# A change to a kernel

A Trainium2 kernel in raw Bass. Each change is traced through the code before it is run; then its result is given, and at the end why.

## The inputs

From the reference program:

~~~python
kernel_name = 'mk_seq_postln_d1_jaxref_r8_52e850'
~~~

The reference program's inputs, by name, type and shape:

~~~text
L0_attn_hidden: float32 [2, 1024, 128]
L0_attn_norm1_w: float32 [128]
L0_attn_norm2_w: float32 [128]
L0_attn_g_wq: float32 [128, 128]
L0_attn_g_kv_down: float32 [128, 32]
L0_attn_g_k_up: float32 [32, 32]
L0_attn_g_v_up: float32 [32, 32]
L0_attn_g_wo: float32 [128, 128]
L0_attn_l_wq: float32 [128, 128]
L0_attn_l_wk: float32 [128, 32]
L0_attn_l_wv: float32 [128, 32]
L0_attn_l_wo: float32 [128, 128]
L0_ffn_W1: float32 [512, 128]
L0_ffn_b1: float32 [512]
L0_ffn_W2: float32 [128, 512]
L0_ffn_b2: float32 [128]
~~~

## The kernel

This version passes the check below. Parts that the changes do not touch are left out, as marked.

~~~python
from contextlib import ExitStack
import numpy as np
import concourse.bass as bass
from concourse import mybir
BATCH, SEQ, D = 2, 1024, 128
HEADS, KV_HEADS, HD, LATENT, WIN = 16, 4, 8, 32, 32
GROUP = HEADS // KV_HEADS
FF = 4 * D
P = 128
TILES = BATCH * SEQ // P
KT = SEQ // P
CT = 4
CHUNK = CT * P
CHUNKS = TILES // CT
UNITS = BATCH * KV_HEADS
QW, KVW = HEADS * HD, KV_HEADS * HD
QKW = QW + KVW
QKH = HEADS + KV_HEADS
PARTS = 3
ROWS3 = PARTS * HD
STACK = PARTS * ROWS3
BANK = 512
SCALE = float(1.0 / np.sqrt(np.float32(HD)))
BASES = (1000000.0, 10000.0)
EPS_RMS, EPS_LN, EPS_Q = 1e-6, 1e-5, 1e-5
MASKED = -1e30
def score_fills():
    fills = []
    for qc in range(SEQ // CHUNK):
        lo = qc * CHUNK
        first = lo // P
        for kt in range(first + 1):
            fills += [[(h, kt, lo, CHUNK)] for h in range(GROUP)]
        fills += [[(h, first + 1, lo + P, CHUNK - P), (h, first + 3, lo + 3 * P, P)] for h in range(GROUP)]
        fills += [[(h, first + 2, lo + 2 * P, 2 * P), (h + 1, first + 2, lo + 2 * P, 2 * P)]
                  for h in range(0, GROUP, 2)]
    return fills
FILLS = score_fills()
PER_STEP = 3
STEPS = len(FILLS) // PER_STEP
FILLS_QC0 = 10
assert len(FILLS) == STEPS * PER_STEP
RING = 4
def value_groups():
    groups, found = {}, {}
    for f, fill in enumerate(FILLS):
        at = 0
        for h, kt, q0, w in fill:
            found.setdefault((f >= FILLS_QC0, kt), []).append((h, kt, q0, w, f, at))
            at += w
    for (qc, kt), pieces in found.items():
        step = min(max(p[4] for p in pieces) // PER_STEP + 1, STEPS - 1)
        groups.setdefault(step, []).append((int(qc), pieces))
    return groups
GROUPS = value_groups()
# ... lines 56 to 59 left out
        for _, pieces in groups:
# ... lines 61 to 70 left out
FREED = slots_freed()
# ... lines 72 to 75 left out
        for _, kt, q0, w in FILLS[PER_STEP * step + n]:
# ... lines 77 to 84 left out
MASKED_STEPS = [s for s in range(STEPS) if diagonal_runs(s)]
LOCAL_STEPS = 2
NEWTON = 3 + 3 * 3
ADDS = {
# ... lines 89 to 98 left out
    def __init__(self, kind, chain=None, **more):
        self.kind, self.chain, self.counts = kind, chain, {}
        self.step = more.get("step")
        self.unit = more.get("unit")
        self.qc = more.get("qc")
        self.bank = more.get("bank", chain.bank if chain else None)
        if chain:
            chain.items[kind] = self
class Chain:
    def __init__(self, what, bank, batch, half, copies):
        self.what, self.bank, self.batch, self.copies = what, bank, batch, copies
        self.half = half
        self.items = {}
def count_up(plan, so_far, times):
    per, seen = {}, {}
    for item in plan:
        for key, n in ADDS.get(item.kind, {}).items():
            per[item.bank, key] = per.get((item.bank, key), 0) + n
    for item in plan:
        for key, n in ADDS.get(item.kind, {}).items():
            at = (item.bank, key)
            seen[at] = seen.get(at, 0) + n
            item.counts[key] = (so_far.get(at, 0), per[at] if times > 1 else 0, seen[at])
    for at, n in per.items():
        so_far[at] = so_far.get(at, 0) + times * n
def place(stages, chain):
    return [(at, Item(kind, chain)) for at, kind in stages]
def merged(*placed):
    return [item for _, item in sorted((x for p in placed for x in p), key=lambda x: x[0])]
def make_plans():
# ... lines 129 to 132 left out
    last = ["O", "W", "Z", "X", "H0", "H1", "H2", "H3", "Y"]
    def staggered(kinds, chain, first, apart=1.0):
        return place([(first + apart * n, k) for n, k in enumerate(kinds)], chain)
# ... lines 136 to 138 left out
    def global_body(chain, stages):
        steps = [(float(n), Item("att", step=n % STEPS, unit=n // STEPS)) for n in range(2 * STEPS)]
        done = [(u * STEPS + s, u, qc) for u in range(2) for qc, s in enumerate((LAST_QC0, STEPS - 1))]
        outs = [(at + 0.1, Item("evac", unit=u, qc=qc)) for at, u, qc in done]
        toks = [(min(at + 2, 2 * STEPS - 1) + 0.2, Item("tok", unit=u, qc=qc, bank=7)) for at, u, qc in done]
        return merged(steps, outs, toks, place(stages, chain))
    chain = Chain("global", 7, 1, None, "dve")
# ... lines 146 to 148 left out
    chain = Chain("local", 7, 0, None, "dve")
# ... lines 150 to 152 left out
    count_up(plans["B"], so_far, 2)
    def local_steps(first, places):
        return [(at, Item("local", step=first + n)) for n, at in enumerate(places)]
    chains = [Chain("local", 6 + n, 1, n, "act") for n in range(2)]
# ... lines 157 to 168 left out
PLANS = make_plans()
def build(nc, hidden, norm1_w, norm2_w, g_wq, g_kv_down, g_k_up, g_v_up, g_wo,
          l_wq, l_wk, l_wv, l_wo, w1, b1, w2, b2, rope_tab, out):
    F32, BF16, I32 = mybir.dt.float32, mybir.dt.bfloat16, mybir.dt.int32
    ACT, ALU, AX = mybir.ActivationFunctionType, mybir.AluOpType, mybir.AxisListType
    PHASE = {"global": 0, "local": 1}
    ctx = ExitStack()
    with ctx:
        def sb(name, shape, dt=F32):
            return ctx.enter_context(nc.sbuf_tensor(name, shape, dt))
        def sem(name):
            return ctx.enter_context(nc.semaphore(name))
        def per_bank(make):
            return {bank: make(bank) for bank in (6, 7)}
        q_rows = nc.dram_tensor("q_rows", (2, UNITS, ROWS3, GROUP, SEQ), BF16, kind="Internal").ap()
        k_rows = nc.dram_tensor("k_rows", (2, UNITS, ROWS3, SEQ), BF16, kind="Internal").ap()
# ... lines 185 to 188 left out
        v_prev = sb("v_prev", [P, TILES, KVW])
        q_parts = sb("q_parts", [GROUP * ROWS3, UNITS, SEQ], BF16)
        k_parts = sb("k_parts", [KV_HEADS * ROWS3, BATCH, SEQ], BF16)
        ident = sb("ident", [P, P])
        ident_bf = sb("ident_bf", [P, P], BF16)
        ones = sb("ones", [P, P])
        band = sb("band", [P, 2, 2, GROUP * WIN], BF16)
        rope = sb("rope", [P, KT, 2, 2 * HD])
        norm_w = [sb("norm_w_global", [P, 1]), sb("norm_w_local", [P, 1])]
        wq_g = sb("wq_g", [P, QW])
        wdown = sb("wdown", [P, LATENT])
        wup = sb("wup", [LATENT, 2 * KVW])
        wqkv_l = sb("wqkv_l", [P, QKW + KVW])
# ... lines 202 to 216 left out
        square = sb("square", [P, CT, QKW])
        rot_b = sb("rot_b", [P, CT // 2, QKW])
        rest = sb("rest", [P, CT, QKW])
        sums, inverse = sb("sums", [P, CT * QKH]), sb("inverse", [P, CT * QKH])
        newton_v, newton_t = sb("newton_v", [P, CT * QKH]), sb("newton_t", [P, CT * QKH])
        stats, moments = sb("stats", [P, CT, 6]), sb("moments", [P, CT, 2])
        qs = [sb(f"qs{i}", [STACK, GROUP, SEQ], BF16) for i in range(2)]
        ks = [sb(f"ks{i}", [STACK, WIN + SEQ], BF16) for i in range(2)]
        wide = sb("wide", [P, RING * PER_STEP, BANK])
        probs = [wide[:, PER_STEP * i:PER_STEP * (i + 1), :] for i in range(RING)]
        probs_l = [wide[:, 2 * i:2 * (i + 1), :] for i in range(2)]
        h_t = {6: wide[:, 4:8, :], 7: wide[:, 8:12, :]}
        vs = [sb(f"vs{i}", [P, KT, 32]) for i in range(2)]
        v_diag = [[sb(f"v_{n}{i}", [P, KT, P]) for i in range(2)] for n in ("own", "before")]
        acc_t = [sb(f"acc_t{i}", [P, BANK]) for i in range(2)]
        sums_inv = sb("sums_inv", [P, CT * GROUP])
        ps = ctx.enter_context(nc.psum_tensor("ps", [P, 8, BANK], F32))
        ACC = 6
# ... lines 235 to 237 left out
        consts = sem("consts")
# ... lines 239 to 241 left out
        read = per_bank(lambda n: sem(f"read{n}"))
# ... lines 243 to 252 left out
        v_ready_g = sem("v_ready_g")
        scored_l, exped_l, weighted_l = sem("scored_l"), sem("exped_l"), sem("weighted_l")
        acc_read_l, out_l = sem("acc_read_l"), sem("out_l")
        inv_l = sem("inv_l")
        v_ready_l = sem("v_ready_l")
        parts_out = [[sem(f"parts_out_{ph}{b}") for b in range(BATCH)] for ph in ("global", "local")]
        stack_in = [sem(f"stack_in{u}") for u in range(2)]
        v_shifted = [sem(f"v_shifted{b}") for b in range(BATCH)]
        stored = sem("stored")
        block = ctx.enter_context(nc.Block())
        LOOPS = {"A": (0, 0), "B": (KV_HEADS, 1)}
        def value(counts, it=0):
            before, per, within = counts
            return it * per + (before + within) if per else before + within
        def tiles(chain, it, first=0, n=CT):
            at = chain.batch * KT + first
            if chain.half is None:
                return bass.ds(it * CT + at, n)
            return slice(at + chain.half * CT, at + chain.half * CT + n)
        def tokens(chain, it):
            return bass.ds(it * CHUNK, CHUNK) if chain.half is None else slice(chain.half * CHUNK, (chain.half + 1) * CHUNK)
        def bank_bf(bank):
            return ps[:, bank, :].bitcast(BF16)
        STACK_DMAS = 1 + PARTS
        OUT_DMAS = 1 + KV_HEADS
        @block.sync
        def _(sp):
            src = hidden.rearrange("b (t p) d -> p (b t) d", p=P)
            def load_x(c):
                sp.dma_start(x0[:, c * CT:(c + 1) * CT, :], src[:, c * CT:(c + 1) * CT, :]).then_inc(x_in[c], 16)
            load_x(0)
            sp.dma_start(norm_w[0][:, :], norm1_w.rearrange("(p a) -> p a", a=1)).then_inc(prep_in, 16)
            sp.dma_start(wdown[:, :], g_kv_down).then_inc(prep_in, 16)
            sp.dma_start(wup[:, 0:KVW], g_k_up).then_inc(prep_in, 16)
            sp.dma_start(wup[:, KVW:2 * KVW], g_v_up).then_inc(prep_in, 16)
            sp.dma_start(wq_g[:, :], g_wq).then_inc(prep_in, 16)
            sp.dma_start(rope[:, :, :, :], rope_tab.rearrange("(t p) h c -> p t h c", p=P)).then_inc(prep_in, 16)
            for c in range(1, CHUNKS):
                load_x(c)
            for dst, s in ((norm_w[1][:, :], norm2_w.rearrange("(p a) -> p a", a=1)),
                           (wo[0][:, :], g_wo), (wo[1][:, :], l_wo), (wqkv_l[:, 0:QW], l_wq),
                           (wqkv_l[:, QW:QKW], l_wk), (wqkv_l[:, QKW:QKW + KVW], l_wv),
                           (b2b[:, :], b2.partition_broadcast(P)),
                           (w1n[:, :, :], w1.rearrange("(a p) d -> p a d", p=P)), (w2n[:, :], w2)):
                sp.dma_start(dst, s).then_inc(rest_in, 16)
            sp.dma_start(b1c[:, :], b1.rearrange("(a p) -> p a", p=P), allow_slow_non_contiguous=True)\
                .then_inc(rest_in, 16)
            def store_parts(chain, it=0):
                out_sem = parts_out[PHASE[chain.what]][chain.batch]
                q_out, k_out = q_rows[PHASE[chain.what]], k_rows[PHASE[chain.what]]
                half = it if chain.half is None else chain.half
                tok = slice(half * CHUNK, (half + 1) * CHUNK)
                unit = chain.batch * KV_HEADS
                sp.wait_ge(read[chain.bank], value(chain.items["K"].counts["use"], it))
                sp.dma_start(k_out[unit:unit + KV_HEADS, :, tok].rearrange("u r n -> (u r) n"),
                             k_parts[:, chain.batch, tok]).then_inc(out_sem, 16)
                for g in range(KV_HEADS):
                    if g % 2 == 0:
                        sp.wait_ge(read[chain.bank], value(chain.items[f"Q{g // 2}"].counts["use"], it))
                    sp.dma_start(q_out[unit + g, :, :, tok].rearrange("r h n -> h r n"),
                                 q_parts[:, unit + g, tok]).then_inc(out_sem, 16)
            def load_stacks(phase, unit):
                u, batch = unit % 2, unit // KV_HEADS
                sp.wait_ge(parts_out[phase][batch], 2 * OUT_DMAS * 16)
                sp.wait_ge(stack_free, phase * UNITS + unit + 1)
                for j in range(PARTS):
                    sp.dma_start(ks[u][j * ROWS3:(j + 1) * ROWS3, WIN:WIN + SEQ],
                                 k_rows[phase, unit, j * HD:(j + 1) * HD, :].unsqueeze(0).broadcast_to([PARTS, HD, SEQ]))\
                        .then_inc(stack_in[u], 16)
                sp.dma_start(qs[u][:, :, :].rearrange("p h n -> p (h n)"),
                             q_rows[phase, unit].rearrange("r h n -> r (h n)").unsqueeze(0)
                             .broadcast_to([PARTS, ROWS3, GROUP * SEQ])).then_inc(stack_in[u], 16)
            def shift_v(b, chains, times):
                for chain in chains:
                    sp.wait_ge(read[chain.bank], value(chain.items["P1"].counts["use"], times - 1))
                ts = slice(b * KT, (b + 1) * KT)
                sp.dma_start(v_prev[WIN:P, ts, :], v_all[0:P - WIN, ts, :]).then_inc(v_shifted[b], 16)
                sp.dma_start(v_prev[0:WIN, b * KT + 1:(b + 1) * KT, :],
                             v_all[P - WIN:P, b * KT:(b + 1) * KT - 1, :]).then_inc(v_shifted[b], 16)
            def chains_of(name):
                return sorted({i.chain for i in PLANS[name] if i.chain}, key=lambda c: c.half or 0)
            def load_all(phase, units):
                for unit in units:
                    load_stacks(phase, unit)
            sp.wait_ge(consts, 1)
            for chain in chains_of("start"):
                store_parts(chain)
            load_all(0, [0, 1, 2])
            store_parts(chains_of("A")[0], 0)
            load_all(0, [3])
            store_parts(chains_of("A")[0], 1)
            load_all(0, [4, 5, 6])
            store_parts(chains_of("B")[0], 0)
            load_all(0, [7])
            store_parts(chains_of("B")[0], 1)
            shift_v(0, chains_of("B"), 2)
            load_all(1, [0, 1, 2, 3])
            for chain in chains_of("C"):
                store_parts(chain)
            shift_v(1, chains_of("C"), 1)
            load_all(1, [4, 5, 6, 7])
            dst = out.rearrange("b (t p) d -> p (b t) d", p=P)
            n = 0
            for name in ("D", "end"):
                for chain in chains_of(name):
                    sp.wait_ge(result[chain.bank], value(chain.items["Y"].counts["y"]))
                    sp.dma_start(dst[:, tiles(chain, 0), :], x1[:, tiles(chain, 0), :]).then_inc(stored, 16)
                    n += 16
            sp.wait_ge(stored, n)
        @block.gpsimd
        def _(pool):
            chained = [0]
            def link(ins):
                chained[0] += 1
                ins.then_inc(pool_c, 1)
                pool.wait_ge(pool_c, chained[0])
            nc.gpsimd.memset(ones[:, :], 1.0)
            nc.gpsimd.memset(ident[:, :], 0.0)
            link(nc.gpsimd.memset(ident_bf[:, :], 0.0))
            for m in (ident, ident_bf):
                last = nc.gpsimd.affine_select(out=m[:, :], in_=m[:, :], compare_op=ALU.not_equal, fill=1.0,
                                               base=0, pattern=[[-1, P]], channel_multiplier=1)
            for i in range(2):
                last = nc.gpsimd.memset(ks[i][:, 0:WIN], 0.0)
                last = nc.gpsimd.memset(vs[i][:, :, :], 1.0)
            last.then_inc(consts, 1)
            def local_constants():
                for i in range(2):
                    for n in range(2):
                        nc.gpsimd.memset(v_diag[n][i][:, :, :], 0.0)
                nc.gpsimd.memset(v_prev[:, :, :], 0.0)
                link(nc.gpsimd.memset(band[:, :, :, :], 0.0))
                for j in range(P // WIN):
                    rows = slice(j * WIN, (j + 1) * WIN)
                    half = band[rows, :, 0, :].rearrange("p t (h q) -> p t h q", h=GROUP)
                    nc.gpsimd.affine_select(out=half, in_=half, compare_op=ALU.is_ge, fill=MASKED, base=0,
                                            pattern=[[0, 2], [0, GROUP], [1, WIN]], channel_multiplier=-1)
                    half = band[rows, :, 1, :].rearrange("p t (h q) -> p t h q", h=GROUP)
                    nc.gpsimd.affine_select(out=half, in_=half, compare_op=ALU.is_gt, fill=MASKED, base=0,
                                            pattern=[[0, 2], [0, GROUP], [-1, WIN]], channel_multiplier=1)
                    for i in range(2):
                        for n in range(2):
                            first = 1 if (n, j) == (1, 0) else 0
                            last = nc.gpsimd.memset(v_diag[n][i][rows, first:, j * WIN + HD:(j + 1) * WIN], 1.0)
                last.then_inc(consts, 1)
                pool.wait_ge(consts, 2)
            def current_outputs(item, it):
                nc.gpsimd.tensor_copy(o_cur[:, :, :], heads_out[:, tiles(item.chain, it), :]).then_inc(o_ready, 1)
            def mask(unit, s):
                pool.wait_ge(exped_g, unit * STEPS + s + 1)
                pool.sem_inc(pool_go, 1)
                for first, n, cols in diagonal_runs(s):
                    for at in cols:
                        blk = probs[s % RING][:, first:first + n, at:at + P]
                        last = nc.gpsimd.affine_select(out=blk, in_=blk, compare_op=ALU.is_ge, fill=0.0, base=0,
                                                       pattern=[[0, n], [1, P]], channel_multiplier=-1)
                last.then_inc(masked_g, 1)
            local_constants()
            for name, (before, batch) in LOOPS.items():
                if name == "B":
                    pool.wait_ge(read[7], value(PLANS["A"][-1].counts["use"], 1))
                with pool.Fori(0, 2) as it:
                    for item in PLANS[name]:
                        if item.kind == "att":
                            unit = it * 2 + (before + item.unit)
                            if item.step == 0:
                                pool.wait_ge(evac_g, unit * 2 + 1)
                                src = v_all[:, batch * KT:(batch + 1) * KT, bass.ds((it * 2 + item.unit) * HD, HD)]
                                nc.gpsimd.tensor_copy(vs[item.unit][:, :, 0:HD], src).then_inc(v_ready_g, 1)
                            if item.step in MASKED_STEPS:
                                mask(unit, item.step)
                        elif item.kind == "ocur":
                            current_outputs(item, it)
            def build_v_diag(unit):
                b, g = unit // KV_HEADS, unit % KV_HEADS
                if unit >= 2:
                    pool.wait_ge(weighted_l, LOCAL_STEPS * (unit - 1))
                if g == 0:
                    pool.wait_ge(v_shifted[b], 32)
                for n, v in ((0, v_all), (1, v_prev)):
                    for j in range(P // WIN):
                        rows = slice(j * WIN, (j + 1) * WIN)
                        last = nc.gpsimd.tensor_copy(v_diag[n][unit % 2][rows, :, j * WIN:j * WIN + HD],
                                                     v[rows, b * KT:(b + 1) * KT, g * HD:(g + 1) * HD])
                last.then_inc(v_ready_l, 1)
                pool.wait_ge(v_ready_l, unit + 1)
            pool.wait_ge(masked_g, UNITS * len(MASKED_STEPS))
            for name in ("C", "D"):
                for item in PLANS[name]:
# ... lines 442 to 448 left out
        def _(act):
            def copy(item, dst, src, **more):
                n = item.bank
                act.wait_ge(filled[n], value(item.counts["use"]))
                nc.scalar.activation(dst, src, more.pop("func", ACT.Copy), **more).then_inc(read[n], 1)
            def side(item):
                c = item.chain
                if c is None or c.copies != "act":
                    return
                n, kind = c.bank, item.kind
                if kind == "O":
                    copy(item, o_t[n][:, :], ps[:, n, :])
                elif kind == "X" and c.what == "tail":
                    copy(item, xn_t[n][:, :], ps[:, n, :])
                elif kind == "X":
                    copy(item, xn_t[n][:, :], ps[:, n, :], scale=norm_w[PHASE[c.what]][:, :])
                elif kind == "L":
                    copy(item, lat_t[n][:, :], ps[0:LATENT, n, :])
                elif kind in ("Q0", "Q1"):
                    g = c.batch * KV_HEADS + 2 * int(kind[1])
                    copy(item, q_parts[:, g:g + 2, tokens(c, 0)],
                         bank_bf(n)[0:GROUP * ROWS3, :].rearrange("p (g n) -> p g n", g=2))
                elif kind in ("H0", "H1", "H2", "H3"):
                    f = int(kind[1])
                    copy(item, h_t[n][:, f, :], ps[:, n, :], func=ACT.Relu, bias=b1c[:, f:f + 1])
            act.wait_ge(prep_in, 6 * 16)
            for item in PLANS["start"]:
                side(item)
            for name, (before, _) in LOOPS.items():
                with act.Fori(0, 2) as it:
                    for item in PLANS[name]:
                        if item.kind == "att":
                            step = (it * 2 + (before + item.unit)) * STEPS + item.step
                            act.wait_ge(scored_g, step + 1)
                            act.wait_ge(p_free_g, step + 1)
                            slot = (item.step % 2) * PER_STEP
                            nc.scalar.activation(probs[item.step % RING][:, :, :], ps[:, slot:slot + PER_STEP, :],
                                                 ACT.Exp, scale=SCALE).then_inc(exped_g, 1)
            act.wait_ge(rest_in, 10 * 16)
            act.wait_ge(parts_out[0][1], 2 * OUT_DMAS * 16)
            for name in ("C", "D", "end"):
                for item in PLANS[name]:
                    if item.kind == "local":
                        s = item.step % LOCAL_STEPS
                        act.wait_ge(scored_l, item.step + 1)
                        if item.step >= 2:
                            act.wait_ge(weighted_l, item.step - 1)
                        nc.scalar.activation(probs_l[s][:, :, :], ps[:, 2 * s:2 * s + 2, :], ACT.Exp, scale=SCALE)\
                            .then_inc(exped_l, 1)
                    else:
                        side(item)
        @block.vector
        def _(dve):
            def linker(item, it):
                sem_, total = dve_link[item.bank], ADDS[item.kind]["link"]
                start, n = value(item.counts["link"], it) - total, [0]
                def link(ins):
                    n[0] += 1
                    ins.then_inc(sem_, 1)
                    dve.wait_ge(sem_, start + n[0])
                def done():
                    assert n[0] == total, (item.kind, n[0])
                return link, done
            def inverse_root(link, y, total, scale, eps):
                n = y.shape[1]
                v, t = newton_v[:, 0:n], newton_t[:, 0:n]
                link(nc.vector.tensor_scalar(v, total, scale, eps, ALU.mult, ALU.add))
                link(nc.vector.tensor_scalar(t.bitcast(I32), v.bitcast(I32), 1, None, ALU.logical_shift_right))
                link(nc.vector.tensor_scalar(y.bitcast(I32), t.bitcast(I32), -1.0, float(0x5F3759DF), ALU.mult, ALU.add))
                for _ in range(3):
                    link(nc.vector.tensor_tensor(t, y, y, ALU.mult))
                    link(nc.vector.scalar_tensor_tensor(out=t, in0=t, scalar=-0.5, in1=v, op0=ALU.mult, op1=ALU.mult))
                    link(nc.vector.scalar_tensor_tensor(out=y, in0=t, scalar=1.5, in1=y, op0=ALU.add, op1=ALU.mult))
            def of_heads(x):
                return x.rearrange("p t (h d) -> p (t h) d", d=HD)
            def wide_bank(n):
                return ps[:, n, :].rearrange("p (t d) -> p t d", d=D)
            def filled_by_pe(item, it):
                dve.wait_ge(filled[item.bank], value(item.counts["use"], it))
            def copy(item, it, dst, src):
                filled_by_pe(item, it)
                nc.vector.tensor_copy(dst, src).then_inc(read[item.bank], 1)
# ... lines 531 to 640 left out
            def normalised(o, dst, link):
                inv = sums_inv[:, :].rearrange("p (t h) -> p t h", h=GROUP)
                link(nc.vector.reciprocal(inv, o[:, :, :, HD]))
                return nc.vector.tensor_tensor(dst.rearrange("p t (h d) -> p t h d", d=HD), o[:, :, :, 0:HD],
                                               inv.unsqueeze(3).broadcast_to([P, CT, GROUP, HD]), ALU.mult)
# ... lines 646 to 703 left out
                        def link(ins):
                            ins.then_inc(inv_l, 1)
                            dve.wait_ge(inv_l, item.step + 1)
# ... lines 707 to 718 left out
        def _(pe):
            def bank_free(item, it):
                before = value(item.counts["use"], it) - 1
                if not isinstance(before, int) or before > 0:
                    pe.wait_ge(read[item.bank], before)
            def transposes(bank, src):
                for t in range(CT):
                    ins = nc.tensor.transpose(ps[:, bank, t * P:(t + 1) * P], src(t), ident[:, :])
                return ins
            def side(item, it=0):
# ... lines 729 to 732 left out
                if kind == "O":
                    if c.half is None:
                        pe.wait_ge(o_ready, value(c.items["ocur"].counts["ocur"], it))
                        ins = transposes(n, lambda t: o_cur[:, t, :])
                    else:
                        if c.what == "tail":
                            pe.wait_ge(out_l, (c.batch + 1) * KV_HEADS * LOCAL_STEPS)
                        ins = transposes(n, lambda t: heads_out[:, tiles(c, 0, t, 1), :].rearrange("p a d -> p (a d)"))
                elif kind == "W":
# ... lines 742 to 744 left out
                elif kind == "X":
                    pe.wait_ge(xs_ready[n], value(c.items["Z" if c.what == "tail" else "F"].counts["xs"], it))
                    ins = transposes(n, lambda t: xs[n][:, t, :])
                elif kind == "L":
# ... lines 749 to 758 left out
                elif kind in ("K", "Q0", "Q1"):
                    if kind == "K":
                        pe.wait_ge(parts_ready[n], value(c.items["N2"].counts["parts"], it))
                    for g, first in enumerate([HEADS] if kind == "K" else [2 * int(kind[1]) * GROUP, (2 * int(kind[1]) + 1) * GROUP]):
                        for t in range(CT):
# ... lines 764 to 774 left out
                elif kind == "gamma":
                    pe.wait_ge(w_sums, 1)
                    ins = nc.tensor.matmul(ps[:, n, 0:2], ones[:, :], wsum[:, :], start=True, stop=True)
                elif kind == "wt1":
                    pe.wait_ge(w_ternary, 1)
                    ins = transposes(n, lambda t: w1n[:, t, :])
                elif kind == "wt2":
                    ins = transposes(n, lambda t: w2n[:, t * P:(t + 1) * P])
                elif kind == "tok":
                    pe.wait_ge(evac_g, item.out_unit * 2 + (item.qc + 4))
                    ins = transposes(n, lambda t: acc_t[item.qc][:, t * P:(t + 1) * P])
                ins.then_inc(filled[n], 1)
            def scores(u, s, pairs):
                if s == 0:
                    pe.wait_ge(stack_in[u], pairs * (16 * STACK_DMAS))
                for n in range(PER_STEP):
                    at = 0
                    for h, kt, q0, w in FILLS[PER_STEP * s + n]:
                        ins = nc.tensor.matmul(ps[:, (s % 2) * PER_STEP + n, at:at + w],
                                               ks[u][:, WIN + kt * P:WIN + (kt + 1) * P], qs[u][:, h, q0:q0 + w],
                                               start=True, stop=True)
                        at += w
                ins.then_inc(scored_g, 1)
            def weighted(u, s, unit):
                for n, (qc, pieces) in enumerate(GROUPS.get(s, [])):
                    if n == 0:
                        if s == min(GROUPS):
                            pe.wait_ge(v_ready_g, unit + 1)
                    last = max(fill for _, _, _, _, fill, _ in pieces) // PER_STEP
                    if last == s:
                        pe.wait_ge(exped_g, unit * STEPS + s + 1)
                    masked = sum(m <= last for m in MASKED_STEPS)
                    if masked:
                        pe.wait_ge(masked_g, unit * len(MASKED_STEPS) + masked)
                    kt = pieces[0][1]
                    if kt == 0:
                        pe.wait_ge(evac_g, unit * 2 + (qc + 3))
                    for h, kt, q0, w, fill, at in pieces:
                        to = q0 - qc * CHUNK
# ... lines 814 to 818 left out
                if FREED[s]:
                    ins.then_inc(p_free_g, FREED[s])
            pe.wait_ge(consts, 1)
            pe.wait_ge(prep_in, 6 * 16)
            pe.sem_inc(stack_free, 2)
            pe.sem_inc(p_free_g, RING)
# ... lines 825 to 828 left out
            for name, (before, _) in LOOPS.items():
                if name == "B":
                    pe.wait_ge(rest_in, 10 * 16)
                with pe.Fori(0, 2) as it:
                    for item in PLANS[name]:
                        if item.kind == "att":
                            u, s = item.unit, item.step
                            unit = it * 2 + (before + u)
                            pairs = it + (before // 2 + 1)
                            pe.wait_ge(exped_g, unit * STEPS + s + 1)
                            if s + 2 < STEPS:
                                scores(u, s + 2, pairs)
# ... lines 841 to 852 left out
            def local_scores(step):
                unit, s = divmod(step, LOCAL_STEPS)
                u = unit % 2
                if step >= 2:
                    pe.wait_ge(exped_l, step - 1)
                if s == 0:
                    pe.wait_ge(stack_in[u], (UNITS // 2 + unit // 2 + 1) * 16 * STACK_DMAS)
                for n in range(2):
                    bank = 2 * s + n
                    nc.tensor.matmul(ps[:, bank, :], ident_bf[:, :], band[:, :, :, :].rearrange("p a b c -> p (a b c)"),
                                     start=True, stop=False, skip_group_check=True)
                    for k2 in range(2):
                        for half in range(2):
                            for j in range(P // WIN):
                                c = (CT * s + 2 * n + k2) * P + j * WIN
                                first = WIN + c if half == 0 else c
                                col = (k2 * 2 + half) * P
                                ins = nc.tensor.matmul(ps[WIN * j:WIN * (j + 1), bank, col:col + P],
                                                       ks[u][:, first:first + WIN], qs[u][:, :, c:c + WIN],
                                                       start=False, stop=(k2 == 1 and half == 1), skip_group_check=True)
                ins.then_inc(scored_l, 1)
            def local_weighted(step):
                unit, s = divmod(step, LOCAL_STEPS)
                pe.wait_ge(exped_l, step + 1)
                if step >= 2:
                    pe.wait_ge(acc_read_l, step - 1)
                if s == 0:
                    pe.wait_ge(v_ready_l, unit + 1)
                for t in range(CT):
                    for half in range(2):
                        ins = nc.tensor.matmul(ps[:, 4 + s, t * P:(t + 1) * P], v_diag[half][unit % 2][:, s * CT + t, :],
                                               probs_l[s][:, t // 2, ((t % 2) * 2 + half) * P:((t % 2) * 2 + half + 1) * P],
                                               start=half == 0, stop=half == 1)
                        if s == 1 and t == half == 0:
                            ins.then_inc(stack_free, 1)
                ins.then_inc(weighted_l, 1)
            pe.wait_ge(consts, 2)
            pe.wait_ge(read[7], value(PLANS["B"][-1].counts["use"], 1))
            for name in ("C", "D", "end"):
                steps = [item.step for item in PLANS[name] if item.kind == "local"]
# ... lines 893 to 902 left out
_INS = ["L0_attn_hidden", "L0_attn_norm1_w", "L0_attn_norm2_w", "L0_attn_g_wq", "L0_attn_g_kv_down",
        "L0_attn_g_k_up", "L0_attn_g_v_up", "L0_attn_g_wo", "L0_attn_l_wq", "L0_attn_l_wk", "L0_attn_l_wv",
        "L0_attn_l_wo", "L0_ffn_W1", "L0_ffn_b1", "L0_ffn_W2", "L0_ffn_b2"]
def rope_table():
    tab = np.zeros((SEQ, 2, 2 * HD), np.float32)
    for n, base in enumerate(BASES):
        inv = np.float32(1.0) / np.float32(base) ** (np.arange(0, HD, 2, dtype=np.float32) / np.float32(HD))
        angle = np.arange(SEQ, dtype=np.float32)[:, None] * inv[None, :].astype(np.float32)
        tab[:, n, 0:HD] = np.repeat(np.cos(angle), 2, axis=1)
        tab[:, n, HD:HD + HD // 2] = -np.sin(angle)
        tab[:, n, HD + HD // 2:] = np.sin(angle)
    return tab
def kernel(**inputs):
# ... lines 916 to 921 left out
    for name in _INS:
        a = _np.ascontiguousarray(inputs[name])
        arrays[f"in_{name}"] = a
        args.append(nc.dram_tensor(f"in_{name}", a.shape, _mybir.dt.from_np(a.dtype), kind="ExternalInput").ap())
    tab = rope_table()
    arrays["in_rope"] = tab
    args.append(nc.dram_tensor("in_rope", tab.shape, _mybir.dt.from_np(tab.dtype), kind="ExternalInput").ap())
    out = nc.dram_tensor("out_0", (BATCH, SEQ, D), _mybir.dt.float32, kind="ExternalOutput").ap()
# ... lines 930 to 933 left out
~~~

## The check

Each version is built for the chip and then run in the instruction-level simulator with its race detector on. The run must end, and the outputs must be finite and agree with the reference within bounds. A version can fail by a data race, a semaphore race, a deadlock, NaN or inf, wrong values, a read of memory that it has not written, or a refusal by the build. The simulator fills memory that was never written with NaN and refuses most reads of bytes that still belong to an earlier tile.

## Change 1, to the kernel above

~~~diff
--- before.py
+++ after.py
@@ -192,7 +192,6 @@
         ident = sb("ident", [P, P])
         ident_bf = sb("ident_bf", [P, P], BF16)
         ones = sb("ones", [P, P])
-        band = sb("band", [P, 2, 2, GROUP * WIN], BF16)
         rope = sb("rope", [P, KT, 2, 2 * HD])
         norm_w = [sb("norm_w_global", [P, 1]), sb("norm_w_local", [P, 1])]
         wq_g = sb("wq_g", [P, QW])
@@ -220,8 +219,9 @@
         sums, inverse = sb("sums", [P, CT * QKH]), sb("inverse", [P, CT * QKH])
         newton_v, newton_t = sb("newton_v", [P, CT * QKH]), sb("newton_t", [P, CT * QKH])
         stats, moments = sb("stats", [P, CT, 6]), sb("moments", [P, CT, 2])
-        qs = [sb(f"qs{i}", [STACK, GROUP, SEQ], BF16) for i in range(2)]
-        ks = [sb(f"ks{i}", [STACK, WIN + SEQ], BF16) for i in range(2)]
+        qs = [sb(f"qs{i}", [P, GROUP, SEQ], BF16) for i in range(2)]
+        ks = [sb(f"ks{i}", [P, WIN + SEQ], BF16) for i in range(2)]
+        kb = [sb(f"kb{i}", [P, WIN + SEQ], BF16) for i in range(2)]
         wide = sb("wide", [P, RING * PER_STEP, BANK])
         probs = [wide[:, PER_STEP * i:PER_STEP * (i + 1), :] for i in range(RING)]
         probs_l = [wide[:, 2 * i:2 * (i + 1), :] for i in range(2)]
@@ -256,7 +256,7 @@
         inv_l = sem("inv_l")
         v_ready_l = sem("v_ready_l")
         parts_out = [[sem(f"parts_out_{ph}{b}") for b in range(BATCH)] for ph in ("global", "local")]
-        stack_in = [sem(f"stack_in{u}") for u in range(2)]
+        stack_in = [[sem(f"stack_in{u}_{part}") for part in ("first", "second", "all")] for u in range(2)]
         v_shifted = [sem(f"v_shifted{b}") for b in range(BATCH)]
         stored = sem("stored")
         block = ctx.enter_context(nc.Block())
@@ -273,7 +273,8 @@
             return bass.ds(it * CHUNK, CHUNK) if chain.half is None else slice(chain.half * CHUNK, (chain.half + 1) * CHUNK)
         def bank_bf(bank):
             return ps[:, bank, :].bitcast(BF16)
-        STACK_DMAS = 1 + PARTS
+        HALF_DMAS = 2 * PARTS
+        LOCAL_DMAS = 1 + 2 * PARTS
         OUT_DMAS = 1 + KV_HEADS
         @block.sync
         def _(sp):
@@ -297,31 +298,43 @@
                 sp.dma_start(dst, s).then_inc(rest_in, 16)
             sp.dma_start(b1c[:, :], b1.rearrange("(a p) -> p a", p=P), allow_slow_non_contiguous=True)\
                 .then_inc(rest_in, 16)
-            def store_parts(chain, it=0):
-                out_sem = parts_out[PHASE[chain.what]][chain.batch]
-                q_out, k_out = q_rows[PHASE[chain.what]], k_rows[PHASE[chain.what]]
+            stores = {(phase, b): 0 for phase in range(2) for b in range(BATCH)}
+            def store(chain, stage, it=0):
+                phase, b = PHASE[chain.what], chain.batch
                 half = it if chain.half is None else chain.half
                 tok = slice(half * CHUNK, (half + 1) * CHUNK)
-                unit = chain.batch * KV_HEADS
-                sp.wait_ge(read[chain.bank], value(chain.items["K"].counts["use"], it))
-                sp.dma_start(k_out[unit:unit + KV_HEADS, :, tok].rearrange("u r n -> (u r) n"),
-                             k_parts[:, chain.batch, tok]).then_inc(out_sem, 16)
-                for g in range(KV_HEADS):
-                    if g % 2 == 0:
-                        sp.wait_ge(read[chain.bank], value(chain.items[f"Q{g // 2}"].counts["use"], it))
-                    sp.dma_start(q_out[unit + g, :, :, tok].rearrange("r h n -> h r n"),
-                                 q_parts[:, unit + g, tok]).then_inc(out_sem, 16)
-            def load_stacks(phase, unit):
+                unit = b * KV_HEADS
+                sp.wait_ge(read[chain.bank], value(chain.items[stage].counts["use"], it))
+                if stage == "K":
+                    sp.dma_start(k_rows[phase, unit:unit + KV_HEADS, :, tok].rearrange("u r n -> (u r) n"),
+                                 k_parts[:, b, tok]).then_inc(parts_out[phase][b], 16)
+                    stores[phase, b] += 1
+                else:
+                    for g in range(unit + 2 * int(stage[1]), unit + 2 * int(stage[1]) + 2):
+                        sp.dma_start(q_rows[phase, g, :, :, tok].rearrange("r h n -> h r n"), q_parts[:, g, tok])\
+                            .then_inc(parts_out[phase][b], 16)
+                        stores[phase, b] += 1
+            def store_all(chain, it=0):
+                for stage in ("K", "Q0", "Q1"):
+                    store(chain, stage, it)
+            def load_stacks(phase, unit, first=0, n=SEQ):
                 u, batch = unit % 2, unit // KV_HEADS
-                sp.wait_ge(parts_out[phase][batch], 2 * OUT_DMAS * 16)
+                landed = stack_in[u][2 if n == SEQ else first // CHUNK]
+                sp.wait_ge(parts_out[phase][batch], stores[phase, batch] * 16)
                 sp.wait_ge(stack_free, phase * UNITS + unit + 1)
-                for j in range(PARTS):
-                    sp.dma_start(ks[u][j * ROWS3:(j + 1) * ROWS3, WIN:WIN + SEQ],
-                                 k_rows[phase, unit, j * HD:(j + 1) * HD, :].unsqueeze(0).broadcast_to([PARTS, HD, SEQ]))\
-                        .then_inc(stack_in[u], 16)
-                sp.dma_start(qs[u][:, :, :].rearrange("p h n -> p (h n)"),
-                             q_rows[phase, unit].rearrange("r h n -> r (h n)").unsqueeze(0)
-                             .broadcast_to([PARTS, ROWS3, GROUP * SEQ])).then_inc(stack_in[u], 16)
+                for dst in (ks, kb)[:phase + 1]:
+                    for j in range(PARTS):
+                        sp.dma_start(dst[u][j * ROWS3:(j + 1) * ROWS3, WIN + first:WIN + first + n],
+                                     k_rows[phase, unit, j * HD:(j + 1) * HD, first:first + n].unsqueeze(0)
+                                     .broadcast_to([PARTS, HD, n])).then_inc(landed, 16)
+                if n == SEQ:
+                    sp.dma_start(qs[u][0:STACK, :, :].rearrange("p h n -> p (h n)"),
+                                 q_rows[phase, unit].rearrange("r h n -> r (h n)").unsqueeze(0)
+                                 .broadcast_to([PARTS, ROWS3, GROUP * SEQ])).then_inc(landed, 16)
+                else:
+                    for j in range(PARTS):
+                        sp.dma_start(qs[u][j * ROWS3:(j + 1) * ROWS3, :, first:first + n],
+                                     q_rows[phase, unit, :, :, first:first + n]).then_inc(landed, 16)
             def shift_v(b, chains, times):
                 for chain in chains:
                     sp.wait_ge(read[chain.bank], value(chain.items["P1"].counts["use"], times - 1))
@@ -331,26 +344,38 @@
                              v_all[P - WIN:P, b * KT:(b + 1) * KT - 1, :]).then_inc(v_shifted[b], 16)
             def chains_of(name):
                 return sorted({i.chain for i in PLANS[name] if i.chain}, key=lambda c: c.half or 0)
-            def load_all(phase, units):
+            def load_global(*units):
                 for unit in units:
-                    load_stacks(phase, unit)
-            sp.wait_ge(consts, 1)
-            for chain in chains_of("start"):
-                store_parts(chain)
-            load_all(0, [0, 1, 2])
-            store_parts(chains_of("A")[0], 0)
-            load_all(0, [3])
-            store_parts(chains_of("A")[0], 1)
-            load_all(0, [4, 5, 6])
-            store_parts(chains_of("B")[0], 0)
-            load_all(0, [7])
-            store_parts(chains_of("B")[0], 1)
+                    for first in (0, CHUNK):
+                        load_stacks(0, unit, first, CHUNK)
+            def load_local(*units):
+                for unit in units:
+                    load_stacks(1, unit)
+            sp.wait_ge(consts, 2)
+            c0, c1 = chains_of("start")
+            store(c0, "K")
+            store(c0, "Q0")
+            load_stacks(0, 0, 0, CHUNK)
+            store(c1, "K")
+            store(c1, "Q0")
+            load_stacks(0, 0, CHUNK, CHUNK)
+            load_global(1)
+            store(c0, "Q1")
+            store(c1, "Q1")
+            load_global(2)
+            store_all(chains_of("A")[0], 0)
+            load_global(3)
+            store_all(chains_of("A")[0], 1)
+            load_global(4, 5, 6)
+            store_all(chains_of("B")[0], 0)
+            load_global(7)
+            store_all(chains_of("B")[0], 1)
             shift_v(0, chains_of("B"), 2)
-            load_all(1, [0, 1, 2, 3])
+            load_local(0, 1, 2, 3)
             for chain in chains_of("C"):
-                store_parts(chain)
+                store_all(chain)
             shift_v(1, chains_of("C"), 1)
-            load_all(1, [4, 5, 6, 7])
+            load_local(4, 5, 6, 7)
             dst = out.rearrange("b (t p) d -> p (b t) d", p=P)
             n = 0
             for name in ("D", "end"):
@@ -373,23 +398,32 @@
                 last = nc.gpsimd.affine_select(out=m[:, :], in_=m[:, :], compare_op=ALU.not_equal, fill=1.0,
                                                base=0, pattern=[[-1, P]], channel_multiplier=1)
             for i in range(2):
-                last = nc.gpsimd.memset(ks[i][:, 0:WIN], 0.0)
-                last = nc.gpsimd.memset(vs[i][:, :, :], 1.0)
+                nc.gpsimd.memset(vs[i][:, :, :], 1.0)
+                nc.gpsimd.memset(ks[i][:, :], 0.0)
+                ins = nc.gpsimd.memset(kb[i][:, :], 0.0)
+            link(ins)
+            for i in range(2):
+                last = nc.gpsimd.memset(qs[i][2 * WIN:P, :, :], 0.0)
             last.then_inc(consts, 1)
+            pool.wait_ge(consts, 1)
             def local_constants():
                 for i in range(2):
                     for n in range(2):
                         nc.gpsimd.memset(v_diag[n][i][:, :, :], 0.0)
-                nc.gpsimd.memset(v_prev[:, :, :], 0.0)
-                link(nc.gpsimd.memset(band[:, :, :, :], 0.0))
+                link(nc.gpsimd.memset(v_prev[:, :, :], 0.0))
+                rows = slice(P - WIN, P)
+                for i in range(2):
+                    place = qs[i][rows, :, :].rearrange("p h (b q) -> p (h b) q", q=WIN)
+                    nc.gpsimd.affine_select(out=place, in_=place, compare_op=ALU.not_equal, fill=1.0, base=0,
+                                            pattern=[[0, GROUP * SEQ // WIN], [1, WIN]], channel_multiplier=-1)
+                    own = ks[i][rows, :].rearrange("p (b k) -> p b k", k=WIN)
+                    nc.gpsimd.affine_select(out=own, in_=own, compare_op=ALU.is_ge, fill=MASKED, base=0,
+                                            pattern=[[0, 1 + SEQ // WIN], [-1, WIN]], channel_multiplier=1)
+                    old = kb[i][rows, :].rearrange("p (b k) -> p b k", k=WIN)
+                    nc.gpsimd.affine_select(out=old, in_=old, compare_op=ALU.is_gt, fill=MASKED, base=0,
+                                            pattern=[[0, 1 + SEQ // WIN], [1, WIN]], channel_multiplier=-1)
                 for j in range(P // WIN):
                     rows = slice(j * WIN, (j + 1) * WIN)
-                    half = band[rows, :, 0, :].rearrange("p t (h q) -> p t h q", h=GROUP)
-                    nc.gpsimd.affine_select(out=half, in_=half, compare_op=ALU.is_ge, fill=MASKED, base=0,
-                                            pattern=[[0, 2], [0, GROUP], [1, WIN]], channel_multiplier=-1)
-                    half = band[rows, :, 1, :].rearrange("p t (h q) -> p t h q", h=GROUP)
-                    nc.gpsimd.affine_select(out=half, in_=half, compare_op=ALU.is_gt, fill=MASKED, base=0,
-                                            pattern=[[0, 2], [0, GROUP], [-1, WIN]], channel_multiplier=1)
                     for i in range(2):
                         for n in range(2):
                             first = 1 if (n, j) == (1, 0) else 0
@@ -786,12 +820,14 @@
                 ins.then_inc(filled[n], 1)
             def scores(u, s, pairs):
                 if s == 0:
-                    pe.wait_ge(stack_in[u], pairs * (16 * STACK_DMAS))
+                    pe.wait_ge(stack_in[u][0], pairs * (16 * HALF_DMAS))
+                elif s == FILLS_QC0 // PER_STEP:
+                    pe.wait_ge(stack_in[u][1], pairs * (16 * HALF_DMAS))
                 for n in range(PER_STEP):
                     at = 0
                     for h, kt, q0, w in FILLS[PER_STEP * s + n]:
                         ins = nc.tensor.matmul(ps[:, (s % 2) * PER_STEP + n, at:at + w],
-                                               ks[u][:, WIN + kt * P:WIN + (kt + 1) * P], qs[u][:, h, q0:q0 + w],
+                                               ks[u][0:STACK, WIN + kt * P:WIN + (kt + 1) * P], qs[u][0:STACK, h, q0:q0 + w],
                                                start=True, stop=True)
                         at += w
                 ins.then_inc(scored_g, 1)
@@ -856,20 +892,18 @@
                 if step >= 2:
                     pe.wait_ge(exped_l, step - 1)
                 if s == 0:
-                    pe.wait_ge(stack_in[u], (UNITS // 2 + unit // 2 + 1) * 16 * STACK_DMAS)
+                    pe.wait_ge(stack_in[u][2], (unit // 2 + 1) * 16 * LOCAL_DMAS)
                 for n in range(2):
                     bank = 2 * s + n
-                    nc.tensor.matmul(ps[:, bank, :], ident_bf[:, :], band[:, :, :, :].rearrange("p a b c -> p (a b c)"),
-                                     start=True, stop=False, skip_group_check=True)
                     for k2 in range(2):
-                        for half in range(2):
+                        for half, keys in enumerate((ks, kb)):
                             for j in range(P // WIN):
                                 c = (CT * s + 2 * n + k2) * P + j * WIN
                                 first = WIN + c if half == 0 else c
                                 col = (k2 * 2 + half) * P
                                 ins = nc.tensor.matmul(ps[WIN * j:WIN * (j + 1), bank, col:col + P],
-                                                       ks[u][:, first:first + WIN], qs[u][:, :, c:c + WIN],
-                                                       start=False, stop=(k2 == 1 and half == 1), skip_group_check=True)
+                                                       keys[u][:, first:first + WIN], qs[u][:, :, c:c + WIN],
+                                                       start=True, stop=True)
                 ins.then_inc(scored_l, 1)
             def local_weighted(step):
                 unit, s = divmod(step, LOCAL_STEPS)
~~~

### Trace

1. Hunks in order.
 - `band` goes.
 - `qs`, `ks` get P rows; `kb` is new.
 - `stack_in` becomes three semaphores per parity.
 - `STACK_DMAS` becomes `HALF_DMAS` = 6 and `LOCAL_DMAS` = 7.
 - `store_parts` is split by stage and counted in `stores`; `load_stacks` can load half of the tokens.
 - The sync order changes and starts at `consts` 2.
 - The Pool memsets cover `ks`, `kb` and `qs[64:128]`; a wait on `consts` 1 follows.
 - `local_constants` writes mask rows 96:128 of `qs`, `ks`, `kb`.
 - `scores` waits twice and reads rows 0:72.
 - `local_scores` drops the band matmul; every matmul is `start=True, stop=True`.

2. Space. STACK = 3*24 = 72, and fewer rows than 128 reserve the same bytes, so the taller `qs` and `ks` cost nothing. `kb` adds 2*1056*2 = 4224 bytes per partition and `band` frees 1024. Growth is 3200 bytes; the full total cannot be formed. Four extra semaphores are few against the 256 on the core, of which some are reserved.

3. Are all 128 contraction rows written before the local matmuls read them? `ks` and `kb` are zeroed whole. DMAs later fill rows 0:72, columns 32 onward. `qs` rows 64:128 are zeroed, rows 0:72 come from the DMA, and rows 72:96 stay zero. Rows 96:128 receive the selects. There is no NaN gap.

4. Pool ordering. The Trainium skill's GPSIMD reference says consecutive Pool instructions are not a barrier between cores. Zeroing `ks`/`kb` ends in `link(ins)`, and the `qs` memsets end in `last.then_inc(consts, 1)` with `pool.wait_ge(consts, 1)`. The selects work in place on partitions 96:128, each core on its own 16 partitions, after that wait. `v_diag` zeroing precedes `link(...v_prev...)`, and the 1.0 memsets follow it. The final increment rides on the last memset; a core finishes its own earlier shares before that one, and completion needs all eight cores. That closes the constants.

5. Could a stack DMA overtake the memset of rows 64:72? Sync now has `sp.wait_ge(consts, 2)` before any store or load, and `local_constants()` waits on nothing that sync produces later. Input loads were issued earlier. Neither a race nor a cycle arises. PE waits `consts` 1 at first and 2 before local work.

6. Mask values. `place`: q - p != 0 keeps 0, otherwise 1, an identity repeated in 4*1024/32 = 128 blocks. `own`: p - k >= 0 keeps 0, otherwise -1e30. The product adds own[q, k], masked for key k > q, which is the old `q - p >= 0` band. `old`: k - p > 0 keeps, so keys k > q survive, the old `is_gt` band. Both buffers have 1056/32 = 33 blocks. `first` is 32 + c or c, with c a multiple of 32: aligned in every block, at c = 0 and at c = 992 alike. At c = 0 the previous block reads `kb` columns 0:32: data rows zero, score 0, exp 1, but `v_prev` is zero there and the denominator ones skip it through `first = 1`. The values hold.

7. PSUM. Each matmul writes partitions 32j:32j+32 and 128 columns, single shot. Does `start=True` in the same bank and quadrant harm earlier columns? The Trainium skill's PSUM page says only bits are cleared, not data, and nothing accumulates afterwards. Per step 2 banks * 2 * 2 * 4 = 32 matmuls fill every column and quadrant. Operands are 128x32 and 128x(4x32), both from partition 0: legal. Exp reads after `scored_l`, attached to the last matmul, and matmuls complete in order.

8. Store counts. c0 K and Q0 give 1 + 2 = 3 stores, so the first load waits 48. c1 K and Q0 make 6, waiting 96. Unit 1 was stored by Q0 (g = 0, 1), so its load at 96 is covered. Both Q1 stages make 10, waiting 160 for units 2 and 3. Batch 1 after both A stores: 10. Local batches: 10 each. The surviving ACT wait of `2 * OUT_DMAS * 16` = 160 is still reached. At each sync wait the count equals everything issued on that semaphore, so no later DMA can fill in. `c0, c1` unpacks two halves, consistent with the old total of 2*5 per batch.

9. Load counts. A half load in phase 0 has three `ks` and three `qs` DMAs: 6*16 = 96, as `HALF_DMAS` asks. `(ks, kb)[:phase + 1]` gives six key DMAs plus one query DMA locally: 112, as `LOCAL_DMAS` asks. For u = 0, pairs is 1, 2 in A and 3, 4 in B. Local waits run from 112 to 448 on the fresh third semaphore. The row layout is unchanged: key part j repeated three times, query rows copied whole for each j.

10. Can step 2 of a global unit touch the second half before its wait? Fills 0 to 9 belong to qc 0 and use queries below 512 and kt 0 to 3, so keys stop at column 32 + 512. Step 2 is fills 6 to 8; fill 10 sits in step 3, and `FILLS_QC0 // PER_STEP` = 3. Step 3 waits the second semaphore. That boundary is exact.

11. Buffer reuse. Unit 2 waits `stack_free` 3 before both halves; the initial value is 2. The global increment is in left-out lines, unchanged. Local unit 0 needs 9, after seven global units; local unit 2 needs 11. The local increment sits behind `exped_l` for step 1 of that unit, hence behind both halves of its scores, so `kb` reads are over too. A later load therefore cannot top up an earlier `stack_in` wait.

12. Deadlock in the new order? Unit 0 needs `stack_free` 1 and unit 1 needs 2, both given by `pe.sem_inc(stack_free, 2)`. Q1 stores follow, then unit 2 waits for unit 0's scores, whose inputs are already loaded. Stage waits on banks 6 and 7 do not depend on the loads in the start plan as printed. No cycle shows. Left-out calls of `scores` and WAR waits on `q_parts` are not guessed at.

13. Weighing: no fault was found. The riskiest access is the 128-row local matmul over pool-written mask rows and DMA-written data rows; `sp.wait_ge(consts, 2)`, `pe.wait_ge(consts, 2)` and the 112-multiple on `stack_in[u][2]` close it. The forecast is a pass, with residual risk in left-out lines and space.

Verdict before the run: it passes the check (chance of passing: 88 in 100).

### Result

The version passed the check.

## Why change 1 passed

A near version failed with a semaphore race:

~~~text
SemaphoreRace: SP (I-93) increments semaphore 142:stack_in0 from 96 to 112 and is not ordered after PE (I-2811)'s wait for it >= 96, which can be met by SP (I-80) (incremented it to 16), SP (I-81) (incremented it to 32), SP (I-82) (incremented it to 48), SP (I-83) (incremented it to 64), SP (I-84) (incremented it to 80), SP (I-85) (incremented it to 96) and also by SP (I-81) (incremented it to 32), SP (I-82) (incremented it to 48), SP (I-83) (incremented it to 64), SP (I-84) (incremented it to 80), SP (I-85) (incremented it to 96) and this update: on hardware the wait may pass after either.
~~~

From that version to this one (the hunks that bear on the fault; one other is left out):

~~~diff
--- before.py
+++ after.py
@@ -257,5 +257,5 @@
         v_ready_l = sem("v_ready_l")
         parts_out = [[sem(f"parts_out_{ph}{b}") for b in range(BATCH)] for ph in ("global", "local")]
-        stack_in = [sem(f"stack_in{u}") for u in range(2)]
+        stack_in = [[sem(f"stack_in{u}_{part}") for part in ("first", "second", "all")] for u in range(2)]
         v_shifted = [sem(f"v_shifted{b}") for b in range(BATCH)]
         stored = sem("stored")
@@ -320,4 +320,5 @@
             def load_stacks(phase, unit, first=0, n=SEQ):
                 u, batch = unit % 2, unit // KV_HEADS
+                landed = stack_in[u][2 if n == SEQ else first // CHUNK]
                 sp.wait_ge(parts_out[phase][batch], stores[phase, batch] * 16)
                 sp.wait_ge(stack_free, phase * UNITS + unit + 1)
@@ -326,13 +327,13 @@
                         sp.dma_start(dst[u][j * ROWS3:(j + 1) * ROWS3, WIN + first:WIN + first + n],
                                      k_rows[phase, unit, j * HD:(j + 1) * HD, first:first + n].unsqueeze(0)
-                                     .broadcast_to([PARTS, HD, n])).then_inc(stack_in[u], 16)
+                                     .broadcast_to([PARTS, HD, n])).then_inc(landed, 16)
                 if n == SEQ:
                     sp.dma_start(qs[u][0:STACK, :, :].rearrange("p h n -> p (h n)"),
                                  q_rows[phase, unit].rearrange("r h n -> r (h n)").unsqueeze(0)
-                                 .broadcast_to([PARTS, ROWS3, GROUP * SEQ])).then_inc(stack_in[u], 16)
+                                 .broadcast_to([PARTS, ROWS3, GROUP * SEQ])).then_inc(landed, 16)
                 else:
                     for j in range(PARTS):
                         sp.dma_start(qs[u][j * ROWS3:(j + 1) * ROWS3, :, first:first + n],
-                                     q_rows[phase, unit, :, :, first:first + n]).then_inc(stack_in[u], 16)
+                                     q_rows[phase, unit, :, :, first:first + n]).then_inc(landed, 16)
             def shift_v(b, chains, times):
                 for chain in chains:
@@ -820,7 +821,7 @@
             def scores(u, s, pairs):
                 if s == 0:
-                    pe.wait_ge(stack_in[u], pairs * (32 * HALF_DMAS) - 16 * HALF_DMAS)
+                    pe.wait_ge(stack_in[u][0], pairs * (16 * HALF_DMAS))
                 elif s == FILLS_QC0 // PER_STEP:
-                    pe.wait_ge(stack_in[u], pairs * (32 * HALF_DMAS))
+                    pe.wait_ge(stack_in[u][1], pairs * (16 * HALF_DMAS))
                 for n in range(PER_STEP):
                     at = 0
~~~

The easiest place to break was the split of one unit's load into two halves. `load_global` issues both halves with only `stack_free` and `parts_out` waits between them; for unit 0 the two `load_stacks` calls also have the K and Q0 stores of `c1` between them. None of these waits is for PE to pass its wait for the first half. The line that keeps it right is `landed = stack_in[u][2 if n == SEQ else first // CHUNK]`: each half counts on its own semaphore, and PE waits for `pairs` times 96 on `stack_in[u][0]` and, at step 3, on `stack_in[u][1]`.

The near version kept one `stack_in[u]`. Its first wait was 1*192 - 96 = 96. The message lists SP (I-80) to SP (I-85), six increments to 96, and SP (I-93), which moves the count from 96 to 112 and is not ordered after the wait. SP (I-93) is the first DMA of unit 0's second half: it is the seventh increment of `stack_in0`, and the first half makes six. It can stand in for one of the six.

The deciding rule is in the message (the wait may pass after either) and in the Trainium skill's DMA page: DMAs in flight that share a semaphore can fill each other's count. On a chip the near version could then read stale first-half rows (not run).

Across units, `sp.wait_ge(stack_free, phase * UNITS + unit + 1)` holds the next load back. The global increment behind it is left out.

The trace in hindsight. The forecast was right. Steps 9 to 11 decided it: six DMAs make 96, step 3 starts the second half, and `stack_free` orders units. The central risk was only partly closed. Step 11's "A later load therefore cannot top up an earlier `stack_in` wait" argues from `stack_free`, which separates units, not the two halves of one unit. The separate semaphores do that, and no step tests it.

Step 4 is false in "each core on its own 16 partitions": the selects' operands start at 96, so cores 0 and 1 serve 96:112 and 112:128. The order still holds through `link(ins)` and `pool.wait_ge(consts, 1)`.

Step 6 is false in "score 0, exp 1" for the whole block at c = 0: the `old` select also fills columns 0:32 of `kb`, so keys k <= q there score -1e30 and give exp 0, and only keys k > q give exp 1. The old band did the same, and neither value counts, because `v_diag` is zero for that block.

Steps 11 and 12 lean on left-out lines for the global `stack_free` increment and the start plan. The result settles these and the space doubt for the checker.

To carry over. When a load is split so that its consumer waits for each part separately, check that DMAs of the later part, issued without waiting for that consumer or for the earlier part's DMAs to land, do not increment the semaphore on which the earlier part is awaited.
